# A change to a kernel

A Trainium2 kernel in raw Bass. Each change is traced through the code before it is run; then its result is given, and at the end why.

## The inputs

From the reference program:

~~~python
kernel_name = 'mk_adj_preln_d4_adj_r2_7baa1c'
~~~

The reference program's inputs, by name, type and shape:

~~~text
x: float32 [128, 64, 384]
adj: float32 [128, 64, 64]
L0_gnn_W_left: float32 [2, 384, 384]
L0_gnn_W_right: float32 [2, 384, 384]
L0_gnn_W_lin: float32 [2, 384, 384]
L0_gnn_b_lin: float32 [2, 384]
L0_gnn_ln_a: float32 [2, 384]
L0_gnn_ln_b: float32 [2, 384]
L1_gnn_Wq: float32 [384, 384]
L1_gnn_bq: float32 [384]
L1_gnn_Wk: float32 [384, 384]
L1_gnn_bk: float32 [384]
L1_gnn_Wv: float32 [384, 384]
L1_gnn_bv: float32 [384]
L1_gnn_beta: float32 []
L2_gnn_Wl: float32 [2, 384, 384]
L2_gnn_bl: float32 [2, 384]
L2_gnn_Ws: float32 [2, 384, 384]
L2_gnn_bs: float32 [2, 384]
L2_gnn_Wr: float32 [2, 384, 384]
L2_gnn_br: float32 [2, 384]
L2_gnn_ln_w: float32 [2, 384]
L2_gnn_ln_b: float32 [2, 384]
L3_gnn_Wq: float32 [384, 384]
L3_gnn_Wk: float32 [384, 384]
L3_gnn_Wv: float32 [384, 384]
L3_gnn_bv: float32 [384]
L3_gnn_Wo: float32 [384, 384]
L3_gnn_bo: float32 [384]
~~~

## The kernel

This version passes the check below. Parts that the changes do not touch are left out, as marked.

~~~python
import itertools
from contextlib import ExitStack
import numpy as np
import concourse.bass as bass
from concourse import mybir
F32 = mybir.dt.float32
F32R = mybir.dt.float32r
ALU = mybir.AluOpType
ACT = mybir.ActivationFunctionType
AX = mybir.AxisListType
P = 128
S = 64
H = 384
C = H // P
B = 128
T = 4
GT = T * P
# ... lines 18 to 32 left out
K_ID, K_SIDE, K_TRI = range(3)
PHASES = [
    dict(kind="gnn", mats=(0, 1, 2), wT=2, wN=1, rows=(V_L0B0,), cols=(), norm=None, first=True, second=False),
    dict(kind="gnn", mats=(3, 4, 5), wT=2, wN=1, rows=(V_L0B1, V_L0A1, V_L0N1), cols=(V_L0A0, V_L0N0), norm=True,
         first=False, second=True),
    dict(kind="att1", mats=(7, 6, 8), wT=2, wN=1, rows=(V_BV,), cols=(V_BK, V_BQ), norm=None, first=False,
         second=False),
    dict(kind="gcn", mats=(9, 10, 11), wT=0, wN=3, rows=(V_BL0, V_BS0, V_BR0), cols=(), norm=None, first=True,
         second=False),
    dict(kind="gcn", mats=(12, 13, 14), wT=0, wN=3, rows=(V_BL1, V_BS1, V_BR1, V_G1, V_N1), cols=(V_G0, V_N0),
         norm=True, first=False, second=True),
    dict(kind="att3", mats=(16, 15, 17, 18), wT=2, wN=1, rows=(V_BV3, V_BO3), cols=(), norm=None, first=False,
# ... lines 45 to 47 left out
class Group:
    def __init__(self, turn, p):
        self.turn, self.p = turn, p
    def __add__(self, d):
        return Group(self.turn, self.p + d)
    @property
    def par(self):
        return self.p % 2
    @property
    def index(self):
        return self.turn * 2 + self.p
    @property
    def slot(self):
        return ((self.turn + self.p // 2) % 2) * 2 + self.p % 2
class Steps:
    def __init__(self, sem):
        self.sem, self.per, self.base = sem, 4, LEAD
    def at(self, g, k):
        return g.turn * (2 * self.per) + (g.p * self.per + k + 1 + self.base)
    def next_phase(self):
        self.base += NG * self.per
# ... lines 69 to 77 left out
def graph_layers(nc, x_in, adj, adj_t, w_all, v_all, v_cols, beta, masks, x_mid, z_mid, out):
    x_view = [t.rearrange("(g t p) f -> g p t f", p=P, t=T) for t in (x_in, x_mid, z_mid, out)]
    adjc_view = adj.rearrange("(g t a) q k -> g (a q) t k", t=T, a=2)
    adjt_view = adj_t.rearrange("(g t a) k q -> g (a k) t q", t=T, a=2)
    w_view = w_all.rearrange("m (c p) o -> m p c o", p=P)
    with ExitStack() as ctx:
        def sb(name, shape, dt=F32):
            return ctx.enter_context(nc.sbuf_tensor(name, shape, dt))
        def sem(name):
# ... lines 87 to 93 stand in the diff
        halfs = sb("halfs", [P, 2, T])
        x_ring = sb("x_ring", [P, 4, T, H])
        z_sb = sb("z_sb", [P, T, H])
        def f32r(first, *shape):
# ... lines 98 to 108 stand in the diff
        biasm = sb("biasm", [P, T, S])
        stats = sb("stats", [P, T, 6])
        mv = sb("mv", [P, T, 2])
        ve = sb("ve", [P, T])
        rstd = sb("rstd", [P, T])
        negb = sb("negb", [P, T])
        v_x = sb("v_x", [P, T, 2, PAIRS, 2 * HD + 2])
        ROOM = 17280
        room = sb("room", [P, ROOM])
        psum = ctx.enter_context(nc.psum_tensor("psum", [P, 8, 512], F32))
        pp = [psum[:, b, :] for b in (0, 1)]
        s_bank, tp, ob = psum[:, 2:6, 0:C * S], psum[:, 6, 0:H], psum[:, 7, :]
        at = [0]
        def take(*shape):
            n = int(np.prod(shape))
            view = room[:, at[0]:at[0] + n]
            at[0] += n
            assert at[0] <= ROOM, at[0]
            names = "abcde"[:len(shape)]
            if len(shape) == 1:
                return view
            return view.rearrange(f"p ({' '.join(names)}) -> p {' '.join(names)}",
                                  **dict(zip(names, shape)))
        q_T = take(2, C, GT)
        k_T = take(2, C, GT)
        s_sb = take(2, HEADS, S)
        p_T = take(PAIRS, P)
        o_n = take(2, H)
        mx = take(2, HEADS)
        am = take(2, HEADS)
        sums = take(2, HEADS)
        rinv = take(2, HEADS)
        at[0] = 0
        h_full = take(2, C, GT)
        n_T = take(C, T, 2, 2, S)
        lin = take(2, T, H + 1)
        sides = take(T, 2, S)
        v_sb = take(T, 2, S)
        ut, et = take(T, S), take(T, S)
        d_x = take(T, P)
        y4 = take(T, H)
        bstat4, bmv4 = take(T, 6), take(T, 2)
# ... lines 151 to 157 stand in the diff
        bstat4c, bmv4c = take(T, 6), take(T, 2)
        nmax4 = take(T)
# ... lines 160 to 166 stand in the diff
        boot, mask_in, par_in = sem("boot"), sem("mask_in"), sem("par_in")
        col_in, w_in, w_split = sem("col_in"), sem("w_in"), sem("w_split")
        v_set = sem("v_set")
        blocks_set = sem("blocks_set")
        init_done = sem("init_done")
        A = {n: s.at for n, s in st.items()}
        def done(ins, name):
            return ins.then_inc(st[name].sem, 1)
        def after(eng, name, g, k):
            eng.wait_ge(st[name].sem, A[name](g, k))
        def settle(eng):
            eng.sem_inc(settled, 1)
        def n_parts(ph):
            return ph["wT"] * C + ph["wN"] * T
        def set_per(ph):
# ... lines 182 to 188 stand in the diff
            used += "" if ph["norm"] else "bn ag ve rstd nb z "
# ... lines 190 to 196 stand in the diff
            ld["z_in"].used = bool(ph["norm"])
            ld["adj_in2"].used = kind == "gnn"
            st["pp"].per = n_parts(ph)
            st["evac_n"].per = ph["wN"] * T
            if ph["wT"]:
# ... lines 202 to 207 stand in the diff
            for s in (*st.values(), *ld.values()):
                s.next_phase()
        def reset():
            for s in st.values():
                s.base = LEAD
            for s in ld.values():
                s.base = 1
        def phases():
            reset()
            for n, ph in enumerate(PHASES):
# ... lines 218 to 220 left out
        def enter(eng, n):
            if n and not PHASES[n]["second"]:
                result = st[result_of(PHASES[n - 1])]
                eng.wait_ge(result.sem, result.base)
        def result_of(ph):
            return "z1" if ph["first"] else "xr"
# ... lines 227 to 234 left out
        T_SLOT, N_SLOT, H_SLOT = (0, 1, 2, 3, 4, 5), (6, 10, 11, 12), (7, 8, 9)
# ... lines 236 to 241 left out
        G_SLOT, GH_SLOT = (0, 1, 2, 3, 4, 5, 6, 7, 11, 12, 13, 14), (8, 9, 10)
# ... lines 243 to 248 left out
        def _(sp):
            sp.wait_ge(boot, 1)
            sp.dma_start(x_ring[:, 0], x_view[0][0]).then_inc(ld["x_in"].sem(Group(0, 0)), 16)
            sp.dma_start(mask[:], masks.rearrange("m p f -> p m f")).then_inc(mask_in, 16)
            sp.dma_start(beta_sb[:], beta.to_broadcast([P, 1])).then_inc(mask_in, 16)
            for n, ph in phases():
# ... lines 255 to 258 left out
                def load_x(src, g, index):
                    sp.wait_ge(ld["stored"].sem(g), ld["stored"].at(g + -4))
                    sp.dma_start(x_ring[:, bass.ds(g.slot, 1)].rearrange("p a t f -> p (a t) f"),
                                 src[bass.ds(index, 1)].rearrange("a p t f -> p (a t) f")).then_inc(
                                     ld["x_in"].sem(g), 16)
                def load_z(g, index):
                    after(sp, "th", g + -1, C - 1)
                    sp.dma_start(z_sb[:], zs[bass.ds(index, 1)].rearrange("a p t f -> p (a t) f")).then_inc(
                        ld["z_in"].sem(g), 16)
                def load_adj(ph, g, index):
                    sp.dma_start(adjc[:, g.par], adjc_view[bass.ds(index, 1)].rearrange(
                        "a p t k -> p (a t) k")).then_inc(ld["adj_in"].sem(g), 16)
                    if ph["kind"] == "gnn":
# ... lines 272 to 288 left out
                for i, r in enumerate(ph["rows"]):
                    sp.dma_start(rows[:, i], v_all[r:r + 1, :].to_broadcast([P, H])).then_inc(par_in, 16)
# ... lines 291 to 301 left out
                def body(g, one, two):
# ... lines 303 to 305 left out
                    dst = zs if ph["first"] else xd
# ... lines 307 to 335 left out
        def _(pool):
# ... lines 337 to 344 left out
            for n, ph in phases():
                kind = ph["kind"]
# ... lines 347 to 363 left out
                if kind == "gnn":
                    if ph["first"]:
                        nc.gpsimd.memset(d_x[:], 0.0).then_inc(blocks_set, 1)
                        nc.gpsimd.memset(lin[:, :, :, H:H + 1], 1.0).then_inc(blocks_set, 1)
                        pool.wait_ge(blocks_set, 2)
                    def sides_of(g):
# ... lines 370 to 373 left out
                        side = mask[:, K_SIDE].rearrange("p (s k) -> p s k", k=S)
# ... lines 375 to 389 left out
                            done(nc.gpsimd.tensor_tensor(d_x[r, :, r], et[r], biasc[r, g.par], ALU.mult), "dT")
# ... lines 391 to 393 left out
                        done(nc.gpsimd.tensor_tensor(root4, bmv4[:, :, 1], halfs[:, 0], ALU.pow), "sq")
                    def affine(g, t):
                        after(pool, "z1", g, t)
                        done(nc.gpsimd.tensor_tensor(y4[:, t], y4[:, t], rows[:, 1], ALU.mult), "m1")
                        after(pool, "m1", g, t)
                        done(nc.gpsimd.tensor_tensor(y4[:, t], y4[:, t], rows[:, 2], ALU.add), "m2")
# ... lines 400 to 415 left out
                elif kind.startswith("att"):
                    def shift(g, t):
                        b = t % 2
                        after(pool, "mxr", g, t)
                        if kind == "att3":
                            after(pool, "absr", g, t)
                        done(nc.gpsimd.tensor_tensor(s_sb[:, b], s_sb[:, b],
                                                     mx[:, b].unsqueeze(2).to_broadcast([P, HEADS, S]),
                                                     ALU.subtract), "sub")
                    def weigh(g, t):
                        b = t % 2
                        if kind == "att3":
                            after(pool, "ri", g, t)
                            done(nc.gpsimd.tensor_tensor(s_sb[:, b], s_sb[:, b],
                                                         rinv[:, b].unsqueeze(2).to_broadcast([P, HEADS, S]),
                                                         ALU.mult), "n0")
                    def add_to_x(g, t):
# ... lines 433 to 436 left out
                        if kind == "att1":
                            after(pool, "o", g, t)
                            settle(pool)
                            done(nc.gpsimd.tensor_tensor(x_t, x_t, o_n[:, t % 2], ALU.add), "xr")
                        else:
                            settle(pool)
                            done(nc.gpsimd.tensor_tensor(x_t, x_t, rows[:, 1], ALU.add), "xb")
# ... lines 444 to 456 left out
                        if one:
                            weigh(g + 1, 0)
                            shift(g + 1, 1)
                        add_to_x(g, 3)
                    shift(Group(0, 0), 0)
                    shift(Group(0, 0), 1)
# ... lines 463 to 471 stand in the diff
                        after(pool, "tp", G + -1, 0)
                        after(pool, "sm", G + -1, 0)
                        done(nc.gpsimd.tensor_tensor(dm, es, adjc[:, G.par], ALU.mult), "dd")
                        after(pool, "dd", G, 0)
                        after(pool, "ri", G + -1, 0)
                        eye = mask[:, K_TRI, S:2 * S].unsqueeze(1).to_broadcast([P, T, S])
                        done(nc.gpsimd.tensor_tensor(dj, dm, eye, ALU.mult), "dg")
                    def sigma_of(g):
                        after(pool, "vv", g, 0)
                        after(pool, "nbb", g + -1, 0)
                        after(pool, "z1", g + -1, T - 1)
                        done(nc.gpsimd.tensor_tensor(scl4c, vv4, halfs[:, 1], ALU.pow), "sq")
                    def affine(g, t):
                        after(pool, "z1", g, t)
                        done(nc.gpsimd.tensor_tensor(y4c[:, t], y4c[:, t], rows[:, 3], ALU.mult), "m1")
                        after(pool, "m1", g, t)
                        done(nc.gpsimd.tensor_tensor(y4c[:, t], y4c[:, t], rows[:, 4], ALU.add), "m2")
# ... lines 489 to 503 left out
        def _(pe):
            pe.wait_ge(boot, 1)
            pe.wait_ge(mask_in, 32)
            ident = mask[:, K_ID]
            for n, ph in phases():
                kind = ph["kind"]
                nT, nP = ph["wT"] * C, n_parts(ph)
                if kind == "gnn":
                    def turn_next(g, first=False):
# ... lines 513 to 516 left out
                        for c in range(C):
                            if c == 2:
                                after(pe, "relu", g, 0)
                            elif first:
                                if n:
                                    after(pe, "evac_n", g, -1)
                            elif c == 0:
                                after(pe, "evac_t", g + -1, 2 * C - 1)
                            else:
                                after(pe, "evac_n", g + -1, 0)
                            for t in range(T):
                                mm = nc.tensor.transpose(bank_of(g + 1, H_SLOT[c])[:, t * P:(t + 1) * P],
                                                         z_sb[:, t, c * P:(c + 1) * P], ident)
                            done(mm, "th")
                    def part(G, j, first=False, turned=True):
                        if j == 0:
                            after(pe, "lo", G, C - 1)
# ... lines 534 to 548 left out
                        dst = bank_of(G, slot_of(j))
                        k = 0
                        for c in range(C):
                            for wpart, hpart in ((w_hi, h_hi2), (w_hi, h_lo2), (w_lo, h_hi2)):
                                if j < 2 * C:
                                    m, oc = divmod(j, C)
                                    mm = nc.tensor.matmul(dst, wpart[m][:, c, oc * P:(oc + 1) * P], hpart[G.par][:, c],
                                                          start=(k == 0), stop=(k == 3 * C - 1))
                                else:
                                    t = j - 2 * C
                                    mm = nc.tensor.matmul(dst[:, 0:H], hpart[G.par][:, c, t * P:(t + 1) * P],
# ... lines 560 to 562 left out
                    def score(G):
                        after(pe, "evac_t", G, 2 * C - 1)
                        after(pe, "mu", G + -1, 0)
                        for t in range(T):
                            for c in range(C):
                                for a in (0, 1):
                                    mm = nc.tensor.matmul(
# ... lines 570 to 573 left out
                    def mix(g, t):
                        if t == 0:
                            after(pe, "dT", g, 1)
                        after(pe, "evac_n", g, t)
                        after(pe, "z1", g + -1, t)
                        done(nc.tensor.matmul(psum[:, 4 + t, 0:H + 1], d_x[:, t], lin[:, g.par, t], start=True, stop=True),
                             "cx")
# ... lines 581 to 595 left out
                    if ph["first"]:
                        pe.wait_ge(blocks_set, 2)
# ... lines 598 to 606 left out
                if kind.startswith("att"):
                    third = kind == "att3"
                    part_slot, h_slot = (A3_SLOT, A3H_SLOT) if third else (A1_SLOT, A1H_SLOT)
                    def turn_next(g, c, first=False):
# ... lines 611 to 623 left out
                        dst = pp[c % 2] if first else bank_of(g + 1, h_slot[c])
                        for t in range(T):
                            mm = nc.tensor.transpose(dst[:, t * P:(t + 1) * P], z_sb[:, t, c * P:(c + 1) * P], ident)
                        done(mm, "th")
                    def part(G, j, first=False, turned=True):
# ... lines 629 to 666 left out
                        dst = bank_of(G, part_slot[j])
                        k = 0
                        for c in range(C):
                            for wpart, hpart in ((w_hi, h_hi2), (w_hi, h_lo2), (w_lo, h_hi2)):
                                if j < 2 * C:
                                    m, oc = divmod(j, C)
                                    mm = nc.tensor.matmul(dst, wpart[m][:, c, oc * P:(oc + 1) * P], hpart[G.par][:, c],
                                                          start=(k == 0), stop=(k == 3 * C - 1))
                                else:
                                    t = j - 2 * C
                                    mm = nc.tensor.matmul(dst[:, 0:H], hpart[G.par][:, c, t * P:(t + 1) * P],
# ... lines 678 to 680 left out
                    def score(g, t):
# ... lines 682 to 684 left out
                        for c in range(C):
                            for a in (0, 1):
                                own = slice(t * P + a * S, t * P + (a + 1) * S)
                                for j in range(HC):
                                    r = slice(j * HD, (j + 1) * HD)
                                    mm = nc.tensor.matmul(psum[a * S:(a + 1) * S, 2 + j, c * S:(c + 1) * S],
# ... lines 691 to 693 left out
                    def turn_p(g, t, half):
# ... lines 695 to 697 left out
                        for i in range(3):
                            u = 2 * (3 * half + i)
                            mm = nc.tensor.transpose(tp[:, i * P:(i + 1) * P],
                                                     s_sb[:, t % 2, u:u + 2].rearrange("p h k -> p (h k)"), ident)
                        done(mm, "tp")
                    def mix(g, t):
                        after(pe, "pt", g, 2 * t + 1)
                        after(pe, "evac_n", g, t)
                        after(pe, "olo" if third else "o", g, t - 1)
                        if third:
                            for c, a, v in itertools.product(range(C), (0, 1), (0, 1)):
                                w = 2 * c + v
                                mm = nc.tensor.matmul(
                                    ob[v * S:(v + 1) * S, c * P + a * S:c * P + (a + 1) * S],
                                    v_x[:, t, a, w, 0:2 * HD], p_T[:, w, a * S:(a + 1) * S],
                                    start=True, stop=True, skip_group_check=True)
                        else:
                            width = 2 * HD + 2
                            for w in range(PAIRS):
                                for a in (0, 1):
                                    own = slice(a * S, (a + 1) * S)
                                    mm = nc.tensor.matmul(ob[own, w * width:(w + 1) * width], p_T[:, w, own],
                                                          v_x[:, t, a, w], start=True, stop=True,
                                                          skip_group_check=True)
                        done(mm, "av")
                    def out(g, t, one, two):
# ... lines 724 to 734 left out
                        dst = bank_of(g + 1, Y_SLOT[t])
                        k = 0
                        for c in range(C):
                            for wpart, opart in ((w_hi, o_hi), (w_hi, o_lo), (w_lo, o_hi)):
                                mm = nc.tensor.matmul(dst[:, 0:H], opart[:, b, c * P:(c + 1) * P],
# ... lines 740 to 742 left out
                    def body(g, one, two):
# ... lines 744 to 765 left out
                        mix(g, 1)
# ... lines 767 to 775 left out
                        mix(g, 2)
# ... lines 777 to 782 left out
                        if third:
                            mix(g, 3)
                            project(9)
                        else:
                            project(9)
                            mix(g, 3)
# ... lines 789 to 808 left out
                else:
                    def turn_next(g, first=False):
# ... lines 811 to 814 left out
                        for c in range(C):
                            if c == 2:
                                after(pe, "relu", g, 0)
                            elif not first:
                                after(pe, "evac_n", g + -1, 6 + c)
                            elif n:
                                after(pe, "evac_n", g, -1)
                            for t in range(T):
                                mm = nc.tensor.transpose(bank_of(g + 1, GH_SLOT[c])[:, t * P:(t + 1) * P],
                                                         z_sb[:, t, c * P:(c + 1) * P], ident)
                            done(mm, "th")
# ... lines 826 to 831 stand in the diff
                            else:
                                after(pe, "evac_n", G + -1, 10 + j)
                        elif j < 8 or j >= 10:
                            after(pe, "evac_n", G, j - 2)
                        elif turned:
                            after(pe, "relu", G + 1, j - 7)
                        else:
                            after(pe, "evac_n", G, 15 - j)
# ... lines 840 to 848 stand in the diff
                    def score(G):
                        after(pe, "relu", G, C - 1)
                        after(pe, "ex", G + -1, T - 1)
                        for t in range(T):
                            for c in range(C):
                                for a in (0, 1):
                                    hh = h_full[:, G.par, c, t * P + a * S:t * P + (a + 1) * S]
                                    mm = nc.tensor.matmul(psum[a * S:(a + 1) * S, 2, t * S:(t + 1) * S], hh, hh,
                                                          start=(c == 0), stop=(c == C - 1))
# ... lines 858 to 882 stand in the diff
                            for j in range(2, 6):
                                part(g + 1, j)
                            turn_d(g + 1)
                            part(g + 1, 6)
                            part(g + 1, 7)
                            if two:
                                turn_next(g + 2)
                            for j in range(8, nP):
# ... lines 891 to 898 stand in the diff
                        part(Group(0, 0), j, first=True)
                    turn_d(Group(0, 0))
                    turn_next(Group(0, 1))
                    pe.wait_ge(w_split, 2 * w_total(n))
                    for j in range(8, nP):
                        part(Group(0, 0), j)
# ... lines 905 to 907 left out
        def _(act):
            act.wait_ge(boot, 1)
            for n, ph in phases():
                kind = ph["kind"]
                att = kind.startswith("att")
# ... lines 913 to 915 left out
                def normed(g, t):
                    if ph["norm"]:
                        return
                    if t == 0:
                        after(act, "nb", g, 0)
                        after(act, "th", g + -1, C - 1)
                    settle(act)
                    done(nc.scalar.activation(z_sb[:, t], x_ring[:, bass.ds(g.slot, 1), t].rearrange(
                        "p a f -> p (a f)"), ACT.Identity, bias=negb[:, t:t + 1], scale=rstd[:, t:t + 1]), "z")
                def activate(g, c):
                    after(act, "th", g, c)
                    dst = h_full[:, g.par, c]
                    src = bank_of(g + 1, (H_SLOT if kind == "gnn" else GH_SLOT)[c])
                    if ph["norm"]:
                        ins = nc.scalar.activation(dst, src, ACT.Relu, bias=cols[:, 1, c:c + 1],
                                                   scale=cols[:, 0, c:c + 1])
                    else:
                        ins = nc.scalar.activation(dst, src, ACT.Relu)
                    done(ins, "relu")
                if att:
                    third = kind == "att3"
                    def top_h(g, c, first=False):
                        after(act, "th", g, c)
                        src = pp[c % 2] if first else bank_of(g + 1, (A3H_SLOT if third else A1H_SLOT)[c])
                        done(nc.scalar.activation(h_hi2[g.par][:, c], src, ACT.Relu), "hi")
                    def keep_t(G, j):
                        after(act, "pp", G, j)
                        m, c = divmod(j, C)
                        dst = (k_T, q_T)[m][:, G.par, c]
                        src = bank_of(G, (A3_SLOT if third else A1_SLOT)[j])
                        if third:
                            ins = nc.scalar.activation(dst, src, ACT.Identity)
                        else:
                            ins = nc.scalar.activation(dst, src, ACT.Identity, bias=cols[:, m, c:c + 1])
# ... lines 950 to 953 left out
                    def keep_p(g, t, half):
                        after(act, "tp", g, 2 * t + half)
                        after(act, "av", g, t - 1)
                        done(nc.scalar.activation(p_T[:, 3 * half:3 * half + 3].rearrange("p i q -> p (i q)"), tp,
                                                  ACT.Identity), "pt")
# ... lines 959 to 1018 left out
                elif kind == "gnn":
                    def keep_n(G, j):
                        after(act, "pp", G, j)
                        side, c = divmod(j, C)
# ... lines 1023 to 1025 left out
                    def exps(G):
                        after(act, "t3", G, 0)
                        after(act, "dT", G + -1, 1)
                        done(nc.scalar.activation(et, ut, ACT.Exp, scale=1.0 / TEMPER), "ex")
                    def scaled(g, t):
                        after(act, "nbb", g, 0)
                        if ph["first"]:
                            dst = x_ring[:, bass.ds(g.slot, 1), t].rearrange("p a f -> p (a f)")
                            settle(act)
                        else:
                            after(act, "xr", g + -1, t)
                            dst = y4[:, t]
                        done(nc.scalar.activation(dst, psum[:, 4 + t, 0:H], ACT.Identity, bias=nscl4[:, t:t + 1],
                                                  scale=scl4[:, t:t + 1]), "z1")
# ... lines 1040 to 1076 left out
                else:
                    def exps(G, t):
                        if t == 0:
                            after(act, "um", G, 0)
                            after(act, "dd", G + -1, 0)
                            after(act, "rp", G + -2, 0)
                        done(nc.scalar.activation(es[:, t], psum[:, 2, t * S:(t + 1) * S], ACT.Exp, scale=1.0 / TEMPER,
                                                  bias=nms4[:, G.par, t:t + 1], accum_out=esum4[:, G.par, t:t + 1]), "ex")
                    def scaled(g, t):
                        after(act, "nbb", g, 0)
                        if ph["first"]:
                            dst = x_ring[:, bass.ds(g.slot, 1), t].rearrange("p a f -> p (a f)")
                            settle(act)
                        else:
                            after(act, "xr", g + -1, t)
# ... lines 1092 to 1099 stand in the diff
                            scaled(g, t)
                        if two:
                            for t in range(T):
                                normed(g + 2, t)
                            for c in range(C):
                                activate(g + 2, c)
                    for t in range(T):
                        normed(Group(0, 0), t)
                    enter(act, n)
                    for c in range(C):
# ... lines 1110 to 1115 stand in the diff
                        activate(Group(0, 1), c)
                    sweep(act, body)
                    continue
        @block.vector
        def _(dve):
            dve.wait_ge(boot, 1)
            dve.wait_ge(mask_in, 32)
            for n, ph in phases():
                kind = ph["kind"]
                att = kind.startswith("att")
                def stats_of(g, *halves):
                    if ph["norm"]:
                        return
                    for half in halves:
                        if half == 0:
                            dve.wait_ge(ld["x_in"].sem(g), ld["x_in"].at(g))
                            after(dve, "ag", g, -1)
                            settle(dve)
                        for t in (2 * half, 2 * half + 1):
                            done(nc.vector.bn_stats(stats[:, t], x_ring[:, bass.ds(g.slot, 1), t].rearrange(
                                "p a f -> p (a f)")), "bn")
                        if half == 1:
                            after(dve, "bn", g, T - 1)
                            after(dve, "nb", g, -1)
                            settle(dve)
# ... lines 1141 to 1145 left out
                def shift_of(g):
# ... lines 1147 to 1150 left out
                    done(nc.vector.scalar_tensor_tensor(out=negb[:], in0=mv[:, :, 0], scalar=-1.0, in1=rstd[:],
                                                        op0=ALU.mult, op1=ALU.mult), "nb")
                def split(g, c):
                    src = h_full[:, g.par, c]
                    after(dve, "relu", g, c)
                    hi, lo = h_hi2[g.par], h_lo2[g.par]
                    done(nc.vector.tensor_copy(hi[:, c], src), "hi")
                    after(dve, "hi", g, c)
                    done(nc.vector.tensor_tensor(lo[:, c], src, hi[:, c].bitcast(F32), ALU.subtract), "lo")
                def keep_nat(g, i):
                    m, t = divmod(i, T)
                    if kind == "gnn":
                        after(dve, "pp", g, 2 * C + i)
                        src = bank_of(g, slot_of(2 * C + i))[:, 0:H]
                        dst = lin[:, g.par, t, 0:H]
                    else:
                        after(dve, "pp", g, i)
                        src = bank_of(g, G_SLOT[i])[:, 0:H]
                        dst = lin3[:, g.par, m, t]
                    done(nc.vector.tensor_tensor(dst, src, rows[:, m], ALU.add), "evac_n")
                def split_w(n, m):
                    k = w_total(n - 1) + m + 1
                    dve.wait_ge(w_in, 16 * k)
                    nc.vector.tensor_copy(w_hi[m][:], w_raw[:]).then_inc(w_split, 1)
                    dve.wait_ge(w_split, 2 * k - 1)
                    nc.vector.tensor_tensor(w_lo[m][:], w_raw[:], w_hi[m][:].bitcast(F32),
# ... lines 1177 to 1185 left out
                if att:
                    scale = SCALE1 if kind == "att1" else SCALE3
                    third = kind == "att3"
                    def low_h(g, c, first=False):
                        after(dve, "hi", g, c)
                        src = pp[c % 2] if first else bank_of(g + 1, (A3H_SLOT if third else A1H_SLOT)[c])
# ... lines 1192 to 1194 left out
                    def keep_v(g, t):
                        after(dve, "pp", g, 2 * C + t)
                        after(dve, "av", g + -1, t)
                        src = bank_of(g, (A3_SLOT if third else A1_SLOT)[2 * C + t])
# ... lines 1199 to 1240 left out
                            done(nc.vector.tensor_reduce(sums[:, b], s_sb[:, b], AX.X, ALU.add), "sm")
# ... lines 1242 to 1263 left out
                    def add_x(g, t):
# ... lines 1265 to 1269 left out
                        src = bank_of(g + 1, Y_SLOT[t])[:, 0:H]
                        done(nc.vector.tensor_tensor(x_t, src, x_t, ALU.add), "xr")
                    def body(g, one, two):
                        def low(c):
# ... lines 1274 to 1338 left out
                elif kind == "gnn":
# ... lines 1340 to 1352 left out
                        done(nc.vector.tensor_scalar(rden4, psum[:, 4:8, H], 1e-10, 1e-3, ALU.add, ALU.mult), "rp")
# ... lines 1354 to 1365 left out
                    def scores_of(G):
                        after(dve, "s", G, 0)
                        after(dve, "aup", G, 1)
                        after(dve, "t3", G + -1, 0)
                        done(nc.vector.tensor_tensor(v_sb.rearrange("p t s k -> p (t s k)"), psum[:, 2, :],
                                                     sides.rearrange("p t s k -> p (t s k)"), ALU.mult), "mu")
                        after(dve, "mu", G, 0)
                        after(dve, "ex", G + -1, 0)
                        done(nc.vector.tensor_tensor(ut, v_sb[:, :, 0], v_sb[:, :, 1], ALU.add), "t3")
                    def add_x(g, t):
# ... lines 1376 to 1378 left out
                        after(dve, "m2", g, t)
                        settle(dve)
                        done(nc.vector.scalar_tensor_tensor(out=x_t, in0=y4[:, t], scalar=0.0, in1=x_t, op0=ALU.max,
                                                            op1=ALU.add), "xr")
                    def body(g, one, two):
# ... lines 1384 to 1402 left out
                        if two:
                            split(g + 2, 0)
                            split(g + 2, 1)
                        if one:
                            keep_nat(g + 1, 1)
                        if two:
                            split(g + 2, 2)
# ... lines 1410 to 1418 left out
                    for c in range(C):
                        split(Group(0, 0), c)
# ... lines 1421 to 1425 left out
                    keep_nat(Group(0, 0), 0)
                    scores_of(Group(0, 0))
                    for c in range(C):
                        split(Group(0, 1), c)
                    for i in (1, 2, 3):
                        keep_nat(Group(0, 0), i)
                    sweep(dve, body)
# ... lines 1433 to 1446 stand in the diff
                        after(dve, "nbb", g + -1, 0)
                        after(dve, "vv", g + -1, 0)
                        settle(dve)
                        for t in range(T):
                            done(nc.vector.bn_aggr(bmv4c[:, t], bstat4c[:, t]), "ba")
                        after(dve, "rr", g + -1, 0)
                        done(nc.vector.scalar_tensor_tensor(out=rden4c, in0=esum4[:, g.par], scalar=1e-10,
                                                            in1=dsum4[:, g.par], op0=ALU.mult, op1=ALU.add), "rp")
                        after(dve, "rp", g, 0)
                        done(nc.vector.tensor_tensor(rsq4, rden4c, rden4c, ALU.mult), "rr")
                        after(dve, "rr", g, 0)
                        after(dve, "ba", g, T - 1)
                        after(dve, "sq", g + -1, 0)
                        done(nc.vector.scalar_tensor_tensor(out=vv4, in0=rsq4, scalar=1e-12, in1=bmv4c[:, :, 1],
                                                            op0=ALU.mult, op1=ALU.add), "vv")
                    def scale_of(g):
                        after(dve, "sq", g, 0)
                        after(dve, "z1", g + -1, T - 1)
                        done(nc.vector.scalar_tensor_tensor(out=nscl4c, in0=bmv4c[:, :, 0], scalar=-1.0, in1=scl4c,
                                                            op0=ALU.mult, op1=ALU.mult), "nbb")
                    def top_of(G):
                        after(dve, "s", G, 0)
                        after(dve, "um", G + -1, 0)
                        done(nc.vector.tensor_reduce(nmax4, psum[:, 2, 0:T * S].rearrange("p (t k) -> p t k", k=S), AX.X,
                                                     ALU.max, negate=True), "nm")
                        after(dve, "nm", G, 0)
                        after(dve, "ex", G + -2, T - 1)
                        done(nc.vector.tensor_scalar(nms4[:, G.par], nmax4, 1.0 / TEMPER, None, ALU.mult), "um")
                    def sums_of(G):
                        after(dve, "dd", G, 0)
                        after(dve, "rp", G + -2, 0)
                        done(nc.vector.tensor_reduce(dsum4[:, G.par], dm, AX.X, ALU.add), "sm")
                        after(dve, "dg", G, 0)
                        after(dve, "cc", G + -2, T - 1)
# ... lines 1481 to 1492 stand in the diff
                            dve.wait_ge(ld["x_in"].sem(g), ld["x_in"].at(g))
                        after(dve, "m2", g, t)
                        settle(dve)
                        done(nc.vector.scalar_tensor_tensor(out=x_t, in0=y4c[:, t], scalar=0.0, in1=x_t, op0=ALU.max,
                                                            op1=ALU.add), "xr")
                    def body(g, one, two):
# ... lines 1499 to 1502 left out
                        def turned(c):
                            if two:
                                split(g + 2, c)
                        def added(*ts):
                            if ph["second"]:
                                for t in ts:
                                    add_x(g, t)
# ... lines 1510 to 1516 stand in the diff
                            top_of(g + 1)
                        variance(g)
                        next_w(g, 0, one)
                        nat(2)
                        if two:
                            stats_of(g + 2, 1)
# ... lines 1523 to 1553 left out
                    for c in range(C):
                        split(Group(0, 0), c)
# ... lines 1556 to 1565 left out
                    for c in range(C):
                        split(Group(0, 1), c)
# ... lines 1568 to 1571 left out
def _masks():
# ... lines 1573 to 1575 left out
    m[K_SIDE] = np.concatenate([k <= q, k > q], axis=1)
    m[K_TRI] = np.concatenate([k < q, k == q], axis=1)
# ... lines 1578 to 1617 left out
~~~

## The check

Each version is built for the chip and then run in the instruction-level simulator with its race detector on. The run must end, and the outputs must be finite and agree with the reference within bounds. A version can fail by a data race, a semaphore race, a deadlock, NaN or inf, wrong values, a read of memory that it has not written, or a refusal by the build. The simulator fills memory that was never written with NaN and refuses most reads of bytes that still belong to an earlier tile.

## Change 1, to the kernel above

~~~diff
--- before.py
+++ after.py
@@ -87,7 +87,7 @@
             return ctx.enter_context(nc.semaphore(name))
         mask = sb("mask", [P, 3, P])
         w_raw = sb("w_raw", [P, C, H])
-        fast = sb("fast", [P, 8 * C * H + 4 * C * GT + 4 * H], F32R)
+        fast = sb("fast", [P, 8 * C * H + 4 * C * (GT + S) + 4 * H], F32R)
         rows = sb("rows", [P, 5, H])
         cols_all = sb("cols_all", [P, len(COLS), C])
         beta_sb = sb("beta_sb", [P, 1])
@@ -98,11 +98,12 @@
             view = fast[:, first:first + int(np.prod(shape))]
             names = "abcde"[:len(shape)]
             return view.rearrange(f"p ({' '.join(names)}) -> p {' '.join(names)}", **dict(zip(names, shape)))
-        WM, HM = C * H, C * GT
+        WM, HM = C * H, C * (GT + S)
         w_hi = [f32r(m * WM, C, H) for m in range(4)]
         w_lo = [f32r((4 + m) * WM, C, H) for m in range(4)]
-        h_hi2 = [f32r(8 * WM + p * HM, C, GT) for p in (0, 1)]
-        h_lo2 = [f32r(8 * WM + (2 + p) * HM, C, GT) for p in (0, 1)]
+        h_hi9 = [f32r(8 * WM + p * HM, C, GT + S) for p in (0, 1)]
+        h_lo9 = [f32r(8 * WM + (2 + p) * HM, C, GT + S) for p in (0, 1)]
+        h_hi2, h_lo2 = [u[:, :, 0:GT] for u in h_hi9], [u[:, :, 0:GT] for u in h_lo9]
         o_hi, o_lo = (f32r(8 * WM + 4 * HM + p * 2 * H, 2, H) for p in (0, 1))
         adjc = sb("adjc", [P, 2, T, S])
         biasc = sb("biasc", [P, 2, T, S])
@@ -151,7 +152,7 @@
         root4, rden4, den4, scl4, nscl4 = (take(T) for _ in range(5))
         at[0] = 2 * C * GT
         lin3 = take(2, 3, T, H)
-        d_x2 = take(2, T, P)
+        d_x2 = take(2, T, S)
         es, dm, dj = take(T, S), take(T, S), take(T, S)
         c4 = take(T, H)
         y4c = take(T, H)
@@ -160,7 +161,7 @@
         nms4, esum4, dsum4, diag4 = (take(2, T) for _ in range(4))
         rden4c, rsq4, vv4, scl4c, nscl4c = (take(T) for _ in range(5))
         names = ("bn ag ve rstd nb z relu hi lo pp evac_t evac_n s stt mxr absr sub ex sm ri n0 tp pt av o "
-                 "olo y xr xb bm bm2 aup alt t1 t2 t3 um nm dd dg dT dT2 cx cc bs ba rp rr vv sq dn rc nbb z1 m1 m2 m3 th mu").split()
+                 "olo y xr xb bm bm2 aup alt t1 t2 t3 um nm dd dg dT dT2 cx cc bs ba rp rr vv sq dn rc nbb z1 m1 m2 m3 th mu ninth").split()
         st = {n: Steps(sem(f"{n}_done")) for n in names}
         ld = {n: Loads([sem(f"{n}_even"), sem(f"{n}_odd")]) for n in "x_in z_in adj_in adj_in2 stored".split()}
         settled = sem("settled")
@@ -182,7 +183,7 @@
             kind = ph["kind"]
             used = "th hi lo pp evac_n s ex tp " + {
                 "gnn": "relu evac_t aup mu t3 dT cx bs ba rp sq dn rc nbb z1 ",
-                "gcn": "relu um nm dd dg sm ri dT cx cc bs ba rp rr vv sq nbb z1 ",
+                "gcn": "relu ninth um nm dd dg sm ri dT cx cc bs ba rp rr vv sq nbb z1 ",
                 "att1": "evac_t stt mxr sub ri pt av o xr bm bm2 ",
                 "att3": "evac_t stt mxr absr sub sm rc ri n0 pt av o olo y xb xr ",
             }[kind]
@@ -190,7 +191,7 @@
             used += "m1 m2 xr " if ph["second"] else ""
             used = [name for name in used.split() if kind != "gnn" or name != "tp"]
             whole = "ve rstd nb bm bm2 " + {"gnn": "s mu t3 ex rp sq dn rc nbb",
-                                            "gcn": "s nm um dd dg sm ri tp rp rr vv sq nbb"}.get(kind, "")
+                                            "gcn": "ninth s nm um dd dg sm ri tp rp rr vv sq nbb"}.get(kind, "")
             for name, s in st.items():
                 s.per = 0 if name not in used else C if name in ("relu", "hi", "lo", "th") else \
                     1 if name in whole.split() else T
@@ -202,6 +203,8 @@
                 st["evac_t"].per = ph["wT"] * C
             if kind == "gnn":
                 st["aup"].per = st["dT"].per = 2
+            if kind == "gcn":
+                st["dT"].per, st["cx"].per = 3, 2
             if kind.startswith("att"):
                 st["tp"].per = st["pt"].per = 2 * T
         def end_phase():
@@ -463,9 +466,6 @@
                     pool.wait_ge(par_in, par_total(n))
                     weigh(Group(0, 0), 0)
                 else:
-                    if ph["first"]:
-                        nc.gpsimd.memset(d_x2[:], 0.0).then_inc(blocks_set, 1)
-                        pool.wait_ge(blocks_set, 3)
                     def attend(G):
                         pool.wait_ge(ld["adj_in"].sem(G), ld["adj_in"].at(G))
                         after(pool, "ex", G, T - 1)
@@ -826,6 +826,8 @@
                     def part(G, j, first=False, turned=True):
                         if j == 0:
                             after(pe, "lo", G, C - 1)
+                        if j == 3 * T - 1:
+                            after(pe, "ninth", G, 0)
                         if j < 2:
                             if first:
                                 after(pe, "relu", G, 1 + j)
@@ -840,9 +842,10 @@
                         dst = bank_of(G, G_SLOT[j])
                         m, t = divmod(j, T)
                         k = 0
+                        first_row = t * P + (S if m == 2 else 0)
                         for c in range(C):
-                            for wpart, hpart in ((w_hi, h_hi2), (w_hi, h_lo2), (w_lo, h_hi2)):
-                                mm = nc.tensor.matmul(dst[:, 0:H], hpart[G.par][:, c, t * P:(t + 1) * P],
+                            for wpart, hpart in ((w_hi, h_hi9), (w_hi, h_lo9), (w_lo, h_hi9)):
+                                mm = nc.tensor.matmul(dst[:, 0:H], hpart[G.par][:, c, first_row:first_row + P],
                                                       wpart[m][:, c, :], start=(k == 0), stop=(k == 3 * C - 1))
                                 k += 1
                         done(mm, "pp")
@@ -858,25 +861,39 @@
                         done(mm, "s")
                     def turn_d(G):
                         after(pe, "dd", G, 0)
-                        after(pe, "dT", G + -1, T - 1)
+                        after(pe, "dT", G + -1, 2)
                         for t in range(T):
                             for a in (0, 1):
                                 mm = nc.tensor.matmul(psum[a * S:(a + 1) * S, 3, t * S:(t + 1) * S], dm[:, t],
                                                       ident[:, a * S:(a + 1) * S], start=True, stop=True)
                         done(mm, "tp")
-                    def mix(g, t):
-                        if t == 0:
-                            after(pe, "dT", g, T - 1)
-                        after(pe, "evac_n", g, 2 * T + t)
-                        after(pe, "cc", g + -1, t)
-                        nc.tensor.matmul(psum[:, 4 + t, 0:H], d_x2[:, 0, t], lin3[:, g.par, 0, t], start=True, stop=False)
-                        done(nc.tensor.matmul(psum[:, 4 + t, 0:H], d_x2[:, 1, t], lin3[:, g.par, 2, t], start=False,
-                                              stop=True), "cx")
+                    def upper(g, t, a, first):
+                        r = slice(a * S, (a + 1) * S)
+                        return nc.tensor.matmul(psum[r, 4 + t, 0:H], d_x2[r, 0, t], lin3[r, g.par, 0, t], start=first,
+                                                stop=not first, skip_group_check=True)
+                    def lower(g, t, a, first):
+                        r = slice((1 - a) * S, (2 - a) * S)
+                        return nc.tensor.matmul(psum[a * S:(a + 1) * S, 4 + t, 0:H], d_x2[r, 1, t],
+                                                lin3[r, g.par, 2, (t - 1 + a) % T], start=first, stop=not first,
+                                                skip_group_check=True)
+                    def mix(g):
+                        after(pe, "dT", g, 2)
+                        after(pe, "evac_n", g, 3 * T - 1)
+                        after(pe, "cc", g + -1, T - 1)
+                        for t, u in ((0, 2), (1, 3)):
+                            upper(g, t, 0, True)
+                            upper(g, t, 1, True)
+                            lower(g, u, 0, True)
+                            lower(g, u, 1, True)
+                        for t, u in ((2, 0), (3, 1)):
+                            upper(g, t, 0, False)
+                            upper(g, t, 1, False)
+                            lower(g, u, 0, False)
+                            done(lower(g, u, 1, False), "cx")
                     def body(g, one, two):
                         if one:
                             part(g + 1, 0)
-                        for t in range(T):
-                            mix(g, t)
+                        mix(g)
                         if one:
                             part(g + 1, 1)
                             score(g + 1)
@@ -891,8 +908,6 @@
                                 part(g + 1, j, turned=two)
                     turn_next(Group(0, 0), first=True)
                     enter(pe, n)
-                    if ph["first"]:
-                        pe.wait_ge(blocks_set, 3)
                     score(Group(0, 0))
                     for j in range(8):
                         pe.wait_ge(w_split, 2 * (w_total(n - 1) + j // T + 1))
@@ -1092,8 +1107,14 @@
                             dst = y4c[:, t]
                         done(nc.scalar.activation(dst, c4[:, t], ACT.Identity, bias=nscl4c[:, t:t + 1],
                                                   scale=scl4c[:, t:t + 1]), "z1")
+                    def ninth_graph(G):
+                        after(act, "lo", G, C - 1)
+                        nc.scalar.activation(h_hi9[G.par][:, :, GT:], h_hi9[G.par][:, :, 0:S].bitcast(F32), ACT.Identity)
+                        done(nc.scalar.activation(h_lo9[G.par][:, :, GT:], h_lo9[G.par][:, :, 0:S].bitcast(F32),
+                                                  ACT.Identity), "ninth")
                     def body(g, one, two):
                         if one:
+                            ninth_graph(g + 1)
                             for t in range(T):
                                 exps(g + 1, t)
                         for t in range(T):
@@ -1110,6 +1131,7 @@
                         activate(Group(0, 0), c)
                     for t in range(T):
                         exps(Group(0, 0), t)
+                    ninth_graph(Group(0, 0))
                     for t in range(T):
                         normed(Group(0, 1), t)
                     for c in range(C):
@@ -1433,14 +1455,13 @@
                     continue
                 else:
                     def gather(g, t):
-                        after(dve, "cx", g, t)
+                        after(dve, "cx", g, t % 2)
                         after(dve, "z1", g + -1, t)
                         done(nc.vector.scalar_tensor_tensor(out=c4[:, t], in0=lin3[:, g.par, 1, t],
                                                             scalar=diag4[:, g.par, t:t + 1], in1=psum[:, 4 + t, 0:H],
                                                             op0=ALU.mult, op1=ALU.add), "cc")
                         after(dve, "cc", g, t)
-                        if t == 0:
-                            after(dve, "ba", g + -1, T - 1)
+                        after(dve, "ba", g + -1, T - 1)
                         done(nc.vector.bn_stats(bstat4c[:, t], c4[:, t]), "bs")
                     def variance(g):
                         after(dve, "bs", g, T - 1)
@@ -1481,12 +1502,15 @@
                         done(nc.vector.tensor_reduce(diag4[:, G.par], dj, AX.X, ALU.add), "ri")
                     def keep_d(G, side):
                         after(dve, "tp", G, 0)
-                        half = (mask[:, K_TRI, 0:S], mask[:, K_SIDE, S:2 * S])[side]
-                        for a in (0, 1):
-                            r = slice(a * S, (a + 1) * S)
-                            done(nc.vector.tensor_tensor(
-                                d_x2[r, side, :, r], psum[r, 3, 0:T * S].rearrange("p (t k) -> p t k", k=S),
-                                half[r].unsqueeze(1).to_broadcast([S, T, S]), ALU.mult), "dT")
+                        d_T = psum[:, 3, 0:T * S].rearrange("p (t k) -> p t k", k=S)
+                        if side == 0:
+                            done(nc.vector.tensor_tensor(d_x2[:, 0], d_T, mask[:, K_TRI, 0:S].unsqueeze(1).to_broadcast(
+                                [P, T, S]), ALU.mult), "dT")
+                            return
+                        below = mask[:, K_SIDE, S:2 * S].unsqueeze(1).to_broadcast([P, T, S])
+                        top, low = slice(0, S), slice(S, 2 * S)
+                        for src, dst in ((top, low), (low, top)):
+                            done(nc.vector.tensor_tensor(d_x2[dst, 1], d_T[src], below[src], ALU.mult), "dT")
                     def add_x(g, t):
                         x_t = x_ring[:, bass.ds(g.slot, 1), t].rearrange("p a f -> p (a f)")
                         if t == 0:
@@ -1510,7 +1534,7 @@
                         if two:
                             stats_of(g + 2, 0)
                         nat(0)
-                        for t in range(T):
+                        for t in (0, 2, 1, 3):
                             gather(g, t)
                         nat(1)
                         if one:
~~~

### Trace

1. Hunks in order.
- `fast` grows from GT to GT+S columns per half of `h`.
- `HM` follows, and `h_hi9`, `h_lo9` are the wide views with `h_hi2`, `h_lo2` as their first GT columns.
- `d_x2` shrinks to `(2, T, S)`.
- A new semaphore `ninth` is added, used in gcn, with per 1.
- In gcn `dT` gets per 3 and `cx` per 2.
- The Pool memset of `d_x2` and both waits `blocks_set, 3` go.
- PE `part` waits on `ninth` at j = 11 and shifts its rows by S when m == 2.
- `turn_d` waits on `dT` index 2.
- `mix` becomes sixteen 64-row matmuls in banks 4 to 7 with two `cx` increments.
- ACT gains `ninth_graph`.
- DVE `gather` waits `cx` index `t % 2`, and waits for `ba` on every t.
- `keep_d` makes three writes.
- The gather loop runs in the order 0, 2, 1, 3.

2. Space. `fast` gains 4·3·64 = 768 words, 3072 bytes. The new size is 9216 + 6912 + 1536 = 17664 words, 70656 bytes. `room` is 69120, `x_ring` 24576, `z_sb` 6144, `rows` 7680, `w_raw` 4608, `mask` 1536, the three adjacency and bias buffers 5120. `v_x` is 12672 if HD is 32, a constant that is left out. The sum is about 202112 bytes plus a few hundred, against the roughly 208 KiB (212992) usable that the Trainium skill's SBUF page gives. It fits on the printed buffers. Inside `room` the views only shrink.

3. The ninth block. Is it written before it is read? `ninth_graph(G)` waits `after(act, "lo", G, C - 1)`, and each `lo` follows its `hi`, so columns 0 to 63 of all three chunks exist. ACT then writes columns 512 to 575 of both buffers. Only `t == 3, m == 2` reads them: first_row = 384 + 64 = 448, ending at 576, which is j = 11. That j has `after(pe, "ninth", G, 0)`. The increment sits on the second activation; the skill calls the ScalarE queue strict FIFO. Group 0 is copied in the prologue and group g+1 in body g, so every group has exactly one increment. No cycle shows: `ninth` needs only `lo`, which j = 0 already needs.

4. Row mapping of `lin3[..., 2, t]`. Partitions 0..63 hold graph 2t+1, and 64..127 hold graph 2t+2, with graph 8 being the copy of graph 0. `lower(g, t, 0, ..)` contracts partitions 64..127 of tile `(t - 1) % 4`: for t = 0 that is tile 3, graph 8 = graph 0; for t = 2 it is tile 1, graph 4. `lower(g, t, 1, ..)` contracts 0..63 of tile t, graph 2t+1. Both match their output half. `keep_d` puts the top half of `d_T` into the low half of `d_x2[:, 1]` and the reverse, so the left operand lies on the same partitions as `lin3`. The start partitions are 0 and 64, and the two inputs of each copy share a half.

5. Memset removal. Are bytes of `d_x2` now read unwritten? Side 0 writes all 128 partitions by T by S; side 1 writes both halves by T by S. Three `dT` increments match per 3, if both calls to `keep_d` remain in the left-out lines, as they must have for the old four. The removed wait at 3 on `blocks_set` went with its increment on Pool and PE.

6. PSUM in `mix`. The skill warns that two row tiles writing one bank × quadrant at once collide. U means `upper`, L `lower`, the digit the tile, a and b the output half. The order is U0a U0b L2a L2b, U1a U1b L3a L3b, U2a U2b L0a L0b, U3a U3b L1a L1b. Each four use the four distinct 64×64 tiles of the array. The pair meeting on bank 6, partitions 0..63, is L2a (third issued) and U2a (ninth); U2a uses the subarray that U1a (fifth) had used, and L3a lies between them on the row tile of L2a. The pair on bank 4 is ten apart. `start=True` comes once per bank × half, so no bit is cleared under an open group. The first `cx` follows L0b, when banks 4 and 6 are complete since matmuls complete in program order; the second covers 5 and 7. `after(dve, "cx", g, t % 2)` therefore names the right increment for each t.

7. `mix(g)` now needs all of `evac_n` up to index 11 at once. Could DVE owe one of those after `gather(g, 0)`? The old `mix(g, 3)` needed index 11, and the old four gathers ran with no `nat` between them, so evacuation 11 of g was already issued before the gathers. No cycle arises here.

8. The loop `for t in (0, 2, 1, 3): gather(g, t)`. Inside `gather` the first instruction ends with `"cc"`, one increment, and the next line, unchanged, is `after(dve, "cc", g, t)`. Does the index still equal the position? `cc` is not in `whole` and gets no override, so its per is T = 4, and `Steps.at` returns the group's offset plus k + 1 + base. With R the value before group g's gathers (base plus 4 per earlier group):
- gather(g, 0): `cc` goes to R+1; the wait is for R+1. It passes.
- gather(g, 2): `cc` goes to R+2; the wait is for R+3.
The third increment belongs to gather(g, 1), which stands later on the same DVE queue, behind this wait.

9. Could something else supply R+3? In the printed code only `gather` is given `"cc"`; PE only waits on it. Could the semaphore sit above base? The line that sets the LEAD value is left out, but in the passing version this wait was what ordered `bn_stats` after the write of `c4[:, t]`, one increment per t. A surplus would have left that read unordered under the race detector. The base also advances by NG·4 per phase, matching the increments. So the count is exact, and the wait cannot be met.

10. What follows: DVE stops at the second gather of the first gcn group. PE's next `mix` waits `after(pe, "cc", g + -1, T - 1)`, and ACT waits `nbb`, which DVE never issues. Neither can free DVE. The `ba` wait made unconditional is on the previous group and harmless.

11. Weighing. Shapes, the ninth copy, the bank order and the `cx` indices all close. The reordered gathers meet a self-wait indexed by t rather than by position; that holds on every schedule, the first time the gcn phase enters its body. Earlier phases do not use the altered loop. The forecast is a deadlock, DVE waiting on its own later instruction.

Verdict before the run: it deadlocks (chance of passing: 4 in 100).

### Result

The version failed with a data race.

~~~text
PsumBankConflict: PSUM bank conflict (core 0): PE WRITE(psum) and the earlier PE WRITE(psum) both use PSUM bank 6, partitions 0-31, and nothing orders them: the earlier instruction is PE instruction #8656 and engine PE is only synchronized with PE instructions through #8644. PSUM collision: two Tensor Engine matmuls from different row tiles (stationary operands at SBUF partitions 64 and 0, tiling mode 64x64) write the same PSUM bank quadrant (partitions 0-63 and 0-63) without ordering. The PE array runs different row tiles of one tiling mode concurrently; on trn2 this is NRT error 1004 (PSUM_COLLISION) at 4 or more fp32 columns per matmul and silently wrong sums at 1-2 columns.
Prior Instruction I-5192 :  PE Matmult out=[dt.float32@psum_set+3072:[[4096, 64], [1, 384]]] in=[dt.float32@room_set+1112448:[[17280, 64], [1, 384]], dt.float32@room_set+1118592:[[17280, 64], [1, 64]]] start_tensor_calc=True stop_tensor_calc=False tile_size=(64, 64) tile_position=(64, 0) 
Current Instruction I-5198 :  PE Matmult out=[dt.float32@psum_set+3072:[[4096, 64], [1, 384]]] in=[dt.float32@room_set+3840:[[17280, 64], [1, 384]], dt.float32@room_set+12416:[[17280, 64], [1, 64]]] start_tensor_calc=False stop_tensor_calc=True tile_size=(64, 64) tile_position=(0, 0) 
~~~

## Trying a fix

Step 6 pairs the right matmuls but takes issue distance for order. The prior instruction, I-5192, is `lower(g, 2, 0, True)`: its stationary operand lies 12672 words into `room` at partition 64. I-5198 is `upper(g, 2, 0, False)`, at word 12416 from partition 0. Both write word 3072, bank 6, partitions 0-63, from different row tiles. `mix` has no wait between its halves, so PE is synchronized only through #8644, short of #8656. All four banks repeat this. The new 64-row `mix` set it off. The second half needs a wait on the first half's completion; operands fix the row tiles, so reordering cannot supply it. Step 8's self-wait on `"cc"` lies behind this fault and is mended too: it must count positions.

~~~diff
--- before.py
+++ after.py
@@ -205,5 +205,5 @@
                 st["aup"].per = st["dT"].per = 2
             if kind == "gcn":
-                st["dT"].per, st["cx"].per = 3, 2
+                st["dT"].per = 3
             if kind.startswith("att"):
                 st["tp"].per = st["pt"].per = 2 * T
@@ -885,6 +885,7 @@
                             upper(g, t, 1, True)
                             lower(g, u, 0, True)
-                            lower(g, u, 1, True)
+                            done(lower(g, u, 1, True), "cx")
                         for t, u in ((2, 0), (3, 1)):
+                            after(pe, "cx", g, u)
                             upper(g, t, 0, False)
                             upper(g, t, 1, False)
@@ -1456,10 +1457,10 @@
                 else:
                     def gather(g, t):
-                        after(dve, "cx", g, t % 2)
+                        after(dve, "cx", g, 2 + t % 2)
                         after(dve, "z1", g + -1, t)
                         done(nc.vector.scalar_tensor_tensor(out=c4[:, t], in0=lin3[:, g.par, 1, t],
                                                             scalar=diag4[:, g.par, t:t + 1], in1=psum[:, 4 + t, 0:H],
                                                             op0=ALU.mult, op1=ALU.add), "cc")
-                        after(dve, "cc", g, t)
+                        after(dve, "cc", g, 2 * (t % 2) + t // 2)
                         after(dve, "ba", g + -1, T - 1)
                         done(nc.vector.bn_stats(bstat4c[:, t], c4[:, t]), "bs")
~~~

`cx` returns to four increments per group, the default T. Indices 0 and 1 close the opening halves and PE waits for each before the same banks are written again; 2 and 3 release banks 4, 6 and 5, 7 to `gather`. The `cc` index becomes 0, 1, 2, 3 in the order 0, 2, 1, 3, so that wait can be met. PE waits only on its own earlier matmuls. The remaining risk is a left-out wait on `cx` or a later hidden fault. Chance of passing: 84 in 100.

The patched version passed the check.

The run confirms the patch as a whole; it was not run on a chip, and the `cc` line was not tested alone. The added `cx` waits cure the conflict. "PE waits only on its own earlier matmuls" fits those waits: `mix` also waits for `dT`, `evac_n` and `cc`. No printed line shows a further wait on `cx`; that the left-out lines hold none that breaks rests on the run.

## Why change 1 failed

The Trainium skill's PSUM page decides: writes from different row tiles of one tiling mode into one bank and quadrant collide when they overlap, and software must synchronize them. The patched `mix` still writes one bank from two row tiles without a wait, as `upper(g, t, 0, True)` and `upper(g, t, 1, True)` do, but in different quadrants, and the check lets that stand. Before, each `mix` matmul contracted 128 partitions: one row tile.

On a chip a real overlap is harmful: the PSUM page measured error 1004 at four or more columns, and here there are 384. Whether these two, six matmuls apart, would overlap is not run and stays unclear.

The trace in hindsight. Step 6 went wrong. It had the very pair, "L2a (third issued) and U2a (ninth)", and closed it on distance, on "L3a lies between them on the row tile of L2a" and on U2a using "the subarray that U1a (fifth) had used". Neither says that the earlier write has ended when the later begins. The bank 4 pair, ten apart, was equally unordered.

Step 8's count holds: the second gather, t = 2, makes `cc` R+2 and waits for R+3. That deadlock is real by the code but no run showed it. The patched version lacks it, because its `cc` wait uses the position, `2 * (t % 2) + t // 2`.

Step 11 went wrong too: it repeated that the bank order closes, and so forecast the deadlock as the first failure. `gather(g, 0)` waits for `cx`, first incremented in change 1 by the twelfth matmul; the conflict is at the ninth.

To carry over. When matmuls from different row tiles of one tiling mode write one PSUM bank and quadrant, look for a wait or an explicit drain that puts the later one after the earlier one's completion, and do not accept issue distance in its place. When two faults stand, check which one's first instruction waits on the other's.
